# A change to a kernel

A Trainium2 kernel in raw Bass. Each change is traced through the code before it is run; then its result is given, and at the end why.

## The inputs

From the reference program:

~~~python
kernel_name = 'mk_macaron_d1_jaxref_r8_f9e9f6'
_drawn_inputs = setup_inputs
def setup_inputs(seed: int=0):
    np.random.seed(seed)
    _w = jnp.asarray
    def _L0_attn_setup():
        import jax, jax.numpy as jnp
        import numpy as np
        B, S, E = (4, 256, 128)
        HIDDEN = 128
        HEADS = 16
        key = jax.random.key(seed)
        k0, k1, k2, k3, k4 = jax.random.split(key, 5)
        inputs = jax.random.normal(k0, (B, S, E), dtype=jnp.float32)
        W_qkv = jax.random.normal(k1, (E, 3 * HIDDEN), dtype=jnp.float32) * 0.02
        b_qkv = jnp.zeros((3 * HIDDEN,), dtype=jnp.float32)
        W_out = jax.random.normal(k2, (HIDDEN, HIDDEN), dtype=jnp.float32) * 0.02
        b_out = jnp.zeros((HIDDEN,), dtype=jnp.float32)
        return {'inputs': inputs, 'W_qkv': W_qkv, 'b_qkv': b_qkv, 'W_out': W_out, 'b_out': b_out}
    _L0_attn_in = _L0_attn_setup()
    def _L0_ffn_setup():
        import jax, jax.numpy as jnp
        import numpy as np
        HIDDEN = 128
        MOE_FF = 64
        SHARED_FF = 352
        NUM_EXPERTS = 16
        TOP_K = 2
        NORM_TOPK = True
        key = jax.random.key(seed)
        ks = jax.random.split(key, 8)
        s = 0.02
        return {'layer_input': jax.random.normal(ks[0], (1, 256, HIDDEN), dtype=jnp.float32), 'gate_w': jax.random.normal(ks[1], (NUM_EXPERTS, HIDDEN), dtype=jnp.float32) * s, 'w_gate_up': jax.random.normal(ks[2], (NUM_EXPERTS, HIDDEN, 2 * MOE_FF), dtype=jnp.float32) * s, 'w_down': jax.random.normal(ks[3], (NUM_EXPERTS, MOE_FF, HIDDEN), dtype=jnp.float32) * s, 'shared_w_gate': jax.random.normal(ks[4], (SHARED_FF, HIDDEN), dtype=jnp.float32) * s, 'shared_w_up': jax.random.normal(ks[5], (SHARED_FF, HIDDEN), dtype=jnp.float32) * s, 'shared_w_down': jax.random.normal(ks[6], (HIDDEN, SHARED_FF), dtype=jnp.float32) * s, 'shared_gate_w': jax.random.normal(ks[7], (1, HIDDEN), dtype=jnp.float32) * s}
    _L0_ffn_in = _L0_ffn_setup()
    _d = {'L0_attn_inputs': _L0_attn_in['inputs'], 'L0_attn_W_qkv': _L0_attn_in['W_qkv'], 'L0_attn_b_qkv': _L0_attn_in['b_qkv'], 'L0_attn_W_out': _L0_attn_in['W_out'], 'L0_attn_b_out': _L0_attn_in['b_out'], 'L0_ffn_gate_w': _L0_ffn_in['gate_w'], 'L0_ffn_w_gate_up': _L0_ffn_in['w_gate_up'], 'L0_ffn_w_down': _L0_ffn_in['w_down'], 'L0_ffn_shared_w_gate': _L0_ffn_in['shared_w_gate'], 'L0_ffn_shared_w_up': _L0_ffn_in['shared_w_up'], 'L0_ffn_shared_w_down': _L0_ffn_in['shared_w_down'], 'L0_ffn_shared_gate_w': _L0_ffn_in['shared_gate_w']}
    _x0 = _d['L0_attn_inputs']
    _d['L0_attn_inputs'] = jax.random.normal(jax.random.fold_in(jax.random.key(seed), 1), (16, 256, 128), dtype=_x0.dtype)
    del _x0
    return _d
def setup_inputs(seed=0):
    import zlib
    import numpy as np
    out = dict(_drawn_inputs(seed))
    spreads = {'L0_attn_b_qkv': (0.0, 0.8), 'L0_attn_b_out': (0.0, 0.1)}
    factors = {'L0_attn_W_qkv': 7.103,
     'L0_attn_W_out': 6.207,
     'L0_ffn_gate_w': 8.0,
     'L0_ffn_w_gate_up': 8.0,
     'L0_ffn_w_down': 8.0,
     'L0_ffn_shared_w_gate': 8.0,
     'L0_ffn_shared_w_up': 8.0,
     'L0_ffn_shared_w_down': 8.0,
     'L0_ffn_shared_gate_w': 8.0}
    for name, (base, spread) in spreads.items():
        noise = np.random.default_rng([zlib.crc32(name.encode()), seed]).standard_normal(out[name].shape)
        drawn = base * np.exp(spread * noise) if base else spread * noise
        out[name] = jnp.asarray(drawn.astype(out[name].dtype))
    for name, factor in factors.items():
        out[name] = (out[name] * factor).astype(out[name].dtype)
    return out
~~~

## The kernel

This version passes the check below. Parts that the changes do not touch are left out, as marked.

~~~python
from contextlib import ExitStack
import concourse.bass as bass
from concourse import mybir
F32 = mybir.dt.float32
F32R = mybir.dt.float32r
U32 = mybir.dt.uint32
ALU = mybir.AluOpType
ACT = mybir.ActivationFunctionType
AX = mybir.AxisListType
P = 128
BATCH, SEQ, D = 16, 256, 128
TOK = BATCH * SEQ
NT = TOK // P
BT = 4
BLK = BT * P
NBLK = TOK // BLK
# ... lines 17 to 20 left out
NR = 18
# ... lines 22 to 28 left out
RG = 32
# ... lines 30 to 32 left out
OC = NR
# ... lines 34 to 37 left out
PIECES = ((0, OC), (OC, OC + CW), (OC + CW, OC + 3 * CW), (OC + 3 * CW, OC + 7 * CW), (OC + 7 * CW, OQ), (OQ, WC))
PIECE_OF_CHUNK = {0: 1, 1: 2, 3: 3, 7: 4}
PH = NBLK * NC
LAG = 4
NA, NH, NSG = 4, 4, 3
NX = 3
HS = 128
LB = 15
LP = LB + 5
# ... lines 47 to 60 stand in the diff
            return ctx.enter_context(nc.sbuf_tensor(name, shape, dt))
        def sem(name):
            return ctx.enter_context(nc.semaphore(name))
        def dram(name, shape):
            return nc.dram_tensor(name, shape, F32, kind="Internal").ap()
        ps = ctx.enter_context(nc.psum_tensor("ps", [P, 8 * BLK], F32))
        def bank(i):
            return ps[:, i * BLK:(i + 1) * BLK]
        G, H, Y, T, R, X = (0, 1), (2, 3), bank(4), bank(5), bank(6), bank(7)
# ... lines 70 to 73 left out
        identr = sb("identr", [P, P], F32R)
        mask_raw, maskr = sb("mask_raw", [P, 4 * P]), sb("maskr", [P, 4 * P], F32R)
# ... lines 76 to 81 left out
        xh, xl = sb("xh", [P, NX, BLK], F32R), sb("xl", [P, NX, BLK], F32R)
# ... lines 83 to 88 left out
        qo, ko = sb("qo", [P, NRING, SEQ], F32R), sb("ko", [P, NRING, SEQ], F32R)
# ... lines 90 to 99 left out
        after = sb("after", [P, BLK])
# ... lines 101 to 105 left out
        comb, combT = sb("comb", [P, BT, NR]), sb("combT", [NR, BLK])
# ... lines 107 to 112 left out
        lgs = sb("lgs", [P, BT * NR])
# ... lines 114 to 119 left out
        rm, rm3 = sb("rm", [P, 2, 32]), sb("rm3", [P, 2, 16, 3])
        mh, ml = sb("mh", [32, 2, P], F32R), sb("ml", [32, 2, P], F32R)
        c_d = dram("c_d", (2 * NBLK, NR, BLK))
# ... lines 123 to 134 left out
        st, ag, ve, rs, nm, xnd, xt, xhd, xld = [sem(k) for k in (
            "st", "ag", "ve", "rs", "nm", "xnd", "xt", "xhd", "xld")]
        lgp, tp, gapd, ti, tanh, thd, ohd, cmd, cbd, ct, cTd = [sem(k) for k in (
            "lgp", "tp", "gapd", "ti", "tanh", "thd", "ohd", "cmd", "cbd", "ct", "cTd")]
        lgd, sec = sem("lgd"), sem("sec")
        c_wr, c_rd = sem("c_wr"), (sem("c_rd0"), sem("c_rd1"))
        st2, ag2, ve2, rs2, nm2, xnd2, xt2, xhd2, xld2 = [sem(k) for k in (
            "st2", "ag2", "ve2", "rs2", "nm2", "xnd2", "xt2", "xhd2", "xld2")]
# ... lines 143 to 147 left out
        sn, fd, rmd, sc, ex, cz, pv, on = [sem(k) for k in ("sn", "fd", "rmd", "sc", "ex", "cz", "pv", "on")]
# ... lines 149 to 152 left out
        op, xup2, xq, xht, vone = [sem(k) for k in ("op", "xup2", "xq", "xht", "vone")]
# ... lines 154 to 159 left out
        def dve_stats_tile(e, r, t):
# ... lines 161 to 163 left out
            elif r - NBLK < NOUT:
                e.wait_ge(xup2, BT * (r - NBLK) + t + 1)
            else:
                e.wait_ge(xup2, BT * NOUT)
                e.wait_ge(xq, r - NBLK - NOUT + 1)
# ... lines 169 to 174 left out
            for t in range(BT):
                dve_stats_tile(e, r, t)
        def dve_aggr(e, r):
            e.wait_ge(st, r + 1)
            if r:
                e.wait_ge(ve, r)
            e.memset(spare[:, :], 0.0)
# ... lines 182 to 197 stand in the diff
        def act_xn_tile(e, r, t):
            if t == 0:
                e.wait_ge(nm, r + 1)
                if r:
                    e.wait_ge(xt, r)
            ins = e.activation(xn[:, t, :], xtile(r, t), ACT.Identity, bias=nmr[:, t:t + 1], scale=rstd[:, t:t + 1])
            if t == BT - 1:
                ins.then_inc(xnd, 1)
# ... lines 206 to 208 left out
        def pe_xt(e, r):
            e.wait_ge(xnd, r + 1)
            if r == 0:
                e.wait_ge(i_ld, 16)
            elif r < 4 or r >= NBLK:
                e.wait_ge(xld, r)
# ... lines 215 to 220 left out
            ins.then_inc(xt, 1)
        def act_xh(e, r):
            e.wait_ge(xt, r + 1)
            if r >= NX:
                e.wait_ge(h_up, NC * (r - NX + 1))
                e.wait_ge(lgp, r - NX + 1)
            e.activation(xh[:, r % NX, :], X, ACT.Copy).then_inc(xhd, 1)
        def dve_xl(e, r):
            e.wait_ge(xhd, r + 1)
            e.tensor_tensor(xl[:, r % NX, :], X, xh[:, r % NX, :].bitcast(F32), ALU.subtract).then_inc(xld, 1)
        def logits(e, o, r):
            for t in range(BT):
                cut, ot_ = slice(t * P, (t + 1) * P), o[:, t * NR:(t + 1) * NR]
                e.matmul(ot_, xh[:, r % NX, cut], wh[:, 0:NR], start=True, stop=False)
                e.matmul(ot_, xl[:, r % NX, cut], wh[:, 0:NR], start=False, stop=False)
                ins = e.matmul(ot_, xh[:, r % NX, cut], wl[:, 0:NR], start=False, stop=True)
            return ins
        def pe_logits(e, r):
            e.wait_ge(xld, r + 1)
# ... lines 240 to 245 left out
            logits(e, R, r).then_inc(lgp, 1)
        lg = lgs[:, :].rearrange("p (t n) -> p t n", n=NR)
# ... lines 248 to 251 left out
        def dve_logits(e, r):
            e.wait_ge(lgp, r + 1)
            e.tensor_copy(lgs[:, :], R[:, 0:BT * NR]).then_inc(lgd, 1)
        def dve_top_tile(e, r, t):
            if t == 0:
                e.wait_ge(lgd, r + 1)
                if r:
                    e.wait_ge(thd, r)
                e.tensor_copy(gap[:, :, 1:2], lg[:, :, GATE:GATE + 1])
            ins = e.max(top[:, t, :], lg[:, t, 0:EXPERTS])
            if t == BT - 1:
                ins.then_inc(tp, 1)
        def dve_top(e, r):
            for t in range(BT):
                dve_top_tile(e, r, t)
        def dve_index_tile(e, r, t):
            _, _, _, second = parts(r)
            if t == 0:
                e.wait_ge(tp, r + 1)
                e.tensor_copy(second, top[:, :, 1:2]).then_inc(sec, 1)
            ins = e.max_index(tidx[:, t, :], top[:, t, :], lg[:, t, 0:EXPERTS])
            if t == BT - 1:
                ins.then_inc(ti, 1)
                e.wait_ge(sec, r + 1)
                e.tensor_tensor(gap[:, :, 0:1], top[:, :, 0:1], second, ALU.subtract).then_inc(gapd, 1)
        def dve_index(e, r):
            for t in range(BT):
                dve_index_tile(e, r, t)
        def act_tanh(e, r):
            e.wait_ge(gapd, r + 1)
            if r:
                e.wait_ge(cmd, r)
                e.wait_ge(ct, r)
# ... lines 285 to 289 left out
            e.activation(wgt[:, :, 1:2], th[:, :, 0:1], ACT.Identity, scale=-0.5, bias=plus[:, 0:1])
            e.activation(comb[:, :, GATE:GATE + 1], th[:, :, 1:2], ACT.Identity, scale=0.5, bias=plus[:, 0:1]).then_inc(tanh, 1)
        def dve_onehot(e, r):
            one1, one2, _, _ = parts(r)
            e.wait_ge(ti, r + 1)
            io = iota[:, :].rearrange("p (t n) -> p t n", n=EXPERTS)
# ... lines 296 to 308 stand in the diff
        def pe_ct(e, r):
            e.wait_ge(cbd, r + 1)
            if r:
                e.wait_ge(cTd, r)
            if r == NBLK + 2:
                e.wait_ge(xq, 1)
            elif r >= 3:
                e.wait_ge(xup, r - 2)
            for t in range(BT):
                ins = e.transpose(T[0:NR, t * P:(t + 1) * P], comb[:, t, :], ident[:, :])
            ins.then_inc(ct, 1)
        def act_ct(e, r):
            e.wait_ge(ct, r + 1)
            if r:
                e.wait_ge(c_wr, 16 * r)
            e.activation(combT[:, :], T[0:NR, :], ACT.Copy).then_inc(cTd, 1)
        def sp_c_write(e, r):
            e.wait_ge(cTd, r + 1)
            e.dma_start(c_d[r], combT[:, :]).then_inc(c_wr, 16)
        def sp_c_read(e, r):
# ... lines 329 to 332 left out
            elif r == NBLK + 1:
                e.wait_ge(qcp, 32)
                e.wait_ge(kcp, 32)
            elif r >= 2:
# ... lines 337 to 346 left out
        def pe_gate(e, n):
            b, c = n // NC, n % NC
            w0 = OC + c * CW
            if c == 0:
                e.wait_ge(xld, b + 1)
            if b == 0 and c in PIECE_OF_CHUNK:
                e.wait_ge(w_lo[PIECE_OF_CHUNK[c]], 1)
            if n == PH:
                e.wait_ge(fd, HS)
            if n % PH >= 2:
                e.wait_ge(silu, n - 1)
            three(e, bank(G[n % 2]), w0 + OG, xh[:, b % NX, :], xl[:, b % NX, :], True, True).then_inc(g_up, 1)
        def pe_hidden(e, n):
# ... lines 360 to 365 left out
            three(e, bank(H[n % 2]), w0 + OU, xh[:, b % NX, :], xl[:, b % NX, :], True, True).then_inc(h_up, 1)
# ... lines 367 to 369 left out
        def pe_down(e, n):
            b, c = n // NC, n % NC
            e.wait_ge(lo, n + 1)
            if c == 0:
                if b:
                    e.wait_ge(yc, b)
                if b == NBLK:
                    e.wait_ge(ex, 4 * 64)
            three(e, Y, OC + c * CW + OD, ah[:, n % NH, :], al[:, n % NH, :], c == 0, c == NC - 1).then_inc(down, 1)
        def act_silu(e, n):
# ... lines 380 to 384 left out
            e.activation(sg[:, n % NSG, :], bank(G[n % 2]), ACT.Silu).then_inc(silu, 1)
        def act_hi(e, n):
# ... lines 387 to 389 left out
            e.activation(ah[:, n % NH, :], act[:, n % NA, :], ACT.Copy).then_inc(hi, 1)
        def dve_prod(e, n):
            e.wait_ge(silu, n + 1)
            e.wait_ge(h_up, n + 1)
            h = bank(H[n % 2])
            e.tensor_tensor(h, sg[:, n % NSG, :], h, ALU.mult).then_inc(prod, 1)
        def dve_scale(e, n):
# ... lines 397 to 404 left out
            e.tensor_tensor(act[:, n % NA, :], bank(H[n % 2]), C[:, b % 2, min(c, NPAIR), :], ALU.mult).then_inc(scaled, 1)
        def pool_lo(e, n):
# ... lines 407 to 409 left out
            e.tensor_tensor(al[:, n % NH, :], act[:, n % NA, :], ah[:, n % NH, :].bitcast(F32), ALU.subtract).then_inc(lo, 1)
        def act_y(e, b):
# ... lines 412 to 414 left out
            e.activation(y_sb[:, :], Y, ACT.Copy).then_inc(yc, 1)
        def pe_y(e, b):
            e.wait_ge(yc, b + 1)
            e.wait_ge(cTd, min(b + 3, NBLK) if b < NBLK else min(b + 3, 2 * NBLK))
            if b >= NBLK:
                e.wait_ge(xq, min(b - NBLK + 2, NBLK - NOUT))
# ... lines 421 to 432 left out
            ins.then_inc(st2, 1)
        def dve_aggr2(e, b):
            e.wait_ge(st2, b + 1)
            if b:
                e.wait_ge(ve2, b)
            e.memset(spare[:, :], 0.0)
# ... lines 439 to 454 stand in the diff
        def act_xn2(e, b):
            e.wait_ge(nm2, b + 1)
            if b:
                e.wait_ge(xt2, b)
            for t in range(BT):
                ins = e.activation(xn2[:, t, :], xtile(b, t), ACT.Identity, bias=nmr2[:, t:t + 1], scale=rstd2[:, t:t + 1])
            ins.then_inc(xnd2, 1)
        def pe_xt2(e, b):
            e.wait_ge(xnd2, b + 1)
            e.wait_ge(xld, min(b + 4, NBLK))
# ... lines 465 to 469 left out
        def act_xh2(e, b):
# ... lines 471 to 473 left out
            e.activation(xh2[:, :], X, ACT.Copy).then_inc(xhd2, 1)
        def dve_xl2(e, b):
            e.wait_ge(xhd2, b + 1)
            e.tensor_tensor(xl2[:, :], X, xh2[:, :].bitcast(F32), ALU.subtract).then_inc(xld2, 1)
# ... lines 478 to 497 left out
        def dve_ql(e, b):
            e.wait_ge(qhd, b + 1)
            e.scalar_tensor_tensor(ql[:, :], X, bq[:, 0:1], qh[:, :].bitcast(F32), ALU.add, ALU.subtract).then_inc(qld, 1)
# ... lines 501 to 505 left out
        def dve_kl(e, b):
            e.wait_ge(khd, b + 1)
            e.scalar_tensor_tensor(kl[:, :], R, bk[:, 0:1], kh[:, :].bitcast(F32), ALU.add, ALU.subtract).then_inc(kld, 1)
# ... lines 509 to 542 left out
        def act_q_order(e, k):
# ... lines 544 to 549 left out
            if k >= 6:
                e.wait_ge(sc, 8 * (k - 5))
            u, t0 = (2 * k) % NRING, (k % 4) * 2 * HT
            e.activation(qo[:, u:u + 2, :].rearrange("p u (b j t) -> p (u b) j t", b=2, t=8),
                         stage[b % 2][:, 0, :, t0:t0 + 2 * HT].rearrange("p j (k t) -> p k j t", t=8), ACT.Copy).then_inc(qcp, 1)
        def pool_k_order(e, k):
# ... lines 556 to 558 left out
            if k == 0:
                e.wait_ge(w_lo[5], 1)
            if k >= 6:
                e.wait_ge(sc, 8 * (k - 5))
            u, t0 = (2 * k) % NRING, (k % 4) * 2 * HT
            e.tensor_copy(ko[:, u:u + 2, :].rearrange("p u (b t j) -> p (u b) t j", b=2, j=NJ),
                          stage[b % 2][:, 1, :, t0:t0 + 2 * HT].rearrange("p j (k t) -> p k t j", t=8)).then_inc(kcp, 1)
# ... lines 566 to 573 stand in the diff
                e.wait_ge(qcp, a // 4 + 1)
                e.wait_ge(kcp, a // 4 + 1)
# ... lines 576 to 586 stand in the diff
            u, g0 = a // 2, 2 * (a % 2)
            o = rm3[:, (u // 4) % 2, :, :].rearrange("p (g u) c -> p g u c", g=4)[:, g0:g0 + 2, u % 4, :]
            src = ps[:, g0 * BLK:(g0 + 2) * BLK].rearrange("p (h c n) -> p h c n", h=2, n=P)[:, :, 0:3, :]
            return e.tensor_reduce(o, src, AX.X, ALU.max, negate=True)
# ... lines 591 to 598 stand in the diff
            e.tensor_copy(mh[:, q % 2, :], o[0:32, :]).then_inc(mhd, 1)
        def dve_ml(e, q, o):
            e.wait_ge(mhd, q + 1)
            e.tensor_tensor(ml[:, q % 2, :], o[0:32, :], mh[:, q % 2, :].bitcast(F32), ALU.subtract).then_inc(mld, 1)
        def act_max(e, q, l):
            e.wait_ge((mhd, mld)[l], q + 1)
            u, src = (4 * q) % NRING, (mh, ml)[l]
            e.dma_start(qo[KD + l::RG, u:u + 4, :].bitcast(F32), src[:, q % 2, :].bitcast(F32)).then_inc(mr[q % 2], 16)
        def pe_weight_mask(e, b):
            k = 2 * b
            if k >= 3:
                e.wait_ge(ex, k - 2)
            e.matmul(bank(4 + k % 3)[:, 0:2 * P], identr[:, :], maskr[:, 2 * P:4 * P], start=True, stop=False, skip_group_check=True)
        def pe_weights(e, b):
            u, g0 = b // 2, 2 * (b % 2)
# ... lines 614 to 617 left out
            for i in range(2):
                k, r = 2 * b + i, slice(RG * (g0 + i), RG * (g0 + i) + KM)
                if k >= 3 and g0 + i:
                    e.wait_ge(ex, k - 2)
                o = bank(4 + k % 3)[:, 0:3 * P].rearrange("p (c n) -> p c n", c=3)[:, 0:3:2, :]
                e.matmul(o, ko[r, s, 0:P], qo[r, s, :], start=(g0 + i > 0), stop=True,
                         skip_group_check=True, tile_position=(RG * (g0 + i), 0))
            for i in range(2):
                k, r = 2 * b + i, slice(RG * (g0 + i), RG * (g0 + i) + KM)
                e.matmul(bank(4 + k % 3)[:, P:2 * P], ko[r, s, P:2 * P], qo[r, s, P:2 * P], start=(g0 + i > 0), stop=True,
                         skip_group_check=True, tile_position=(RG * (g0 + i), 0)).then_inc(sc, 1)
        def weights_of(v, g):
            return prob[:, v % NPR, 9:12, :] if g == 0 else prob[:, v % NPR, g - 1:g + 6:3, :]
        def act_exp(e, k):
            v, g = k // 4, k % 4
            e.wait_ge(sc, k + 1)
# ... lines 634 to 638 left out
            e.activation(weights_of(v, g), bank(4 + k % 3)[:, 0:3 * P].rearrange("p (c n) -> p c n", c=3), ACT.Exp).then_inc(ex, 1)
        def pool_causal(e, v):
            e.wait_ge(ex, 4 * v + 4)
# ... lines 642 to 644 left out
        def pe_pv(e, v):
# ... lines 646 to 654 left out
            for part in range(2):
                for g in range(4):
                    o = O[RG * g:RG * g + VC, c0 + part * P:c0 + SEQ]
                    w = weights_of(v, g)[:, 0:3:2, :] if part == 0 else weights_of(v, g)[:, 1, :]
                    ins = e.matmul(o, vsb[:, b % 3, :, g * 16 + 2 * u + part], w, start=(part == 0), stop=(part == 1),
                                   skip_group_check=True, tile_position=(0, RG * g))
# ... lines 661 to 686 left out
        def dve_recip(e, b):
            e.wait_ge(s_rd, 16 * (b + 1))
            e.reciprocal(sums[:, :], sums[:, :]).then_inc(rcd, 1)
# ... lines 690 to 702 left out
        def act_sah(e, b):
# ... lines 704 to 706 left out
            e.activation(sah[:, :], sat[:, :], ACT.Copy).then_inc(sahd, 1)
        def pool_sal(e, b):
            e.wait_ge(sahd, b + 1)
            e.tensor_tensor(sal[:, :], sat[:, :], sah[:, :].bitcast(F32), ALU.subtract).then_inc(sald, 1)
        def out_tiles(b):
            return 4 * min(b, NOUT) + max(b - NOUT, 0)
        def pe_out_tile(e, o, b, t):
# ... lines 714 to 717 left out
            cut = slice(t * P, (t + 1) * P)
            e.matmul(o, ones[:, :], bo_h[:, :], start=True, stop=False)
            e.matmul(o, ones[:, :], bo_l[:, :], start=False, stop=False)
            e.matmul(o, sah[:, cut], wh[:, OO:OO + P], start=False, stop=False)
            e.matmul(o, sah[:, cut], wl[:, OO:OO + P], start=False, stop=False)
            return e.matmul(o, sal[:, cut], wh[:, OO:OO + P], start=False, stop=True)
        def dve_out_tile(e, o, b, t):
            return e.tensor_tensor(xtile(b, t), o, xtile(b, t), ALU.add)
        def pe_out_block(e, b):
            if b == NOUT:
                e.wait_ge(ex, 256)
            else:
                e.wait_ge(cTd, NBLK + b - NOUT + 2)
# ... lines 731 to 736 left out
        def spare_op(t):
            if t % 8 == 2 and t >= 10:
                return "max", (t - 10) // 8, 0
            for b in range(NOUT):
                if t - 16 * b in OUT_T:
                    return "out", b, OUT_T.index(t - 16 * b)
            for r in range(2):
                if t in XT_T[r]:
                    return "xt", NBLK + r, XT_T[r].index(t)
                if t == LG_T[r]:
                    return "logits", NBLK + r, 0
                if t in CT_T[r]:
                    return "ct", NBLK + r, CT_T[r].index(t)
# ... lines 750 to 755 stand in the diff
            if what == "max":
                e.wait_ge(rmd, b + 1)
                ins = e.transpose(o[0:32, :], rm[:, b % 2, :], ident[:, :])
                if t > HS:
                    ins.then_inc(sn, 1)
            if what == "out":
                pe_out_tile(e, o, b, k).then_inc(op, 1)
            if what == "xt":
                if k == 0:
                    e.wait_ge(xnd, b + 1)
# ... lines 766 to 771 stand in the diff
            if what == "ct":
                if k == 0:
                    e.wait_ge(cbd, b + 1)
# ... lines 775 to 795 stand in the diff
                    e.wait_ge(xht, 3 * (b - NBLK) + k + 1)
# ... lines 797 to 808 stand in the diff
            e.matmul(o, identr[:, :], maskr[:, :], start=True, stop=True)
        TEND = 2 * 63 + LP + 4
        def leads(n):
            b = n // NC
            return b + 2 if (b + 2) // NBLK == b // NBLK else None
        with nc.Block() as block:
            @block.tensor
            def _(e):
                def moe_step(n):
                    m, s = n // PH, n % PH
                    b, c = n // NC, n % NC
                    lead = leads(n)
# ... lines 821 to 833 left out
                    if m == 1 and b < NBLK + 4 and c == 2:
                        pe_out_block(e, b - NBLK + NOUT)
                    if c == 5:
                        if b % NBLK:
                            pe_y(e, b - 1)
                        if lead:
                            pe_xt(e, lead)
                    if c == 7 and lead:
                        pe_logits(e, lead)
# ... lines 843 to 854 left out
                for t in range(TEND):
# ... lines 856 to 870 left out
                    if 8 <= t < 14:
                        pe_keep_clock(e, Y)
                        pe_keep_clock(e, Y)
# ... lines 874 to 877 left out
                    if t == LB:
                        pe_k(e, NBLK - 1)
                        e.wait_ge(xup, NBLK)
                    if t == LB + 1:
                        pe_v(e, NBLK - 1)
                        e.wait_ge(kld, NBLK)
                    if 2 <= t < HS + 3:
                        e.wait_ge(fd, min(t - 1, HS))
                    if t < HS + 3:
                        pe_spare(e, t)
                    if t < HS:
                        pe_masks(e, t)
                    if 0 <= t - LB < HS and (t - LB) % 2 == 0:
                        pe_weight_mask(e, t - LB)
# ... lines 892 to 897 stand in the diff
                    if t == HS + 6:
# ... lines 899 to 906 stand in the diff
                        pe_hidden(e, PH + 1)
                for n in range(PH, 2 * PH):
                    moe_step(n)
                for n in range(2 * PH - LAG, 2 * PH):
                    pe_down(e, n)
                pe_y(e, 2 * NBLK - 1)
            @block.scalar
            def _(e):
                for i, (lo_t, hi_t) in enumerate(((0, 4), (4, 8), (8, 16), (16, 32))):
                    e.dma_start(x[:, lo_t:hi_t, :], x_in[lo_t * P:hi_t * P, :].rearrange("(t p) d -> p t d", p=P)).then_inc(x_ld[i], 16)
                def w_part(i):
                    cut = slice(*PIECES[i])
                    e.wait_ge(w_ld[i], 16)
                    if i < 5:
                        e.activation(wh[:, cut], raw[:, cut], ACT.Copy).then_inc(w_hi, 1)
                    else:
                        e.activation(wh[:, OQ:OK], raw[:, OQ:OK], ACT.Copy, scale=SCALE)
                        e.activation(wh[:, OK:], raw[:, OK:], ACT.Copy).then_inc(w_hi, 1)
                def consts():
                    e.wait_ge(c_ld, 16 * 5)
                    e.activation(bq[:, :], bq[:, :], ACT.Copy, scale=SCALE).then_inc(bias_ok, 1)
                    e.activation(maskr[:, :], mask_raw[:, :], ACT.Copy).then_inc(msk, 1)
                    e.activation(identr[:, :], ident[:, :], ACT.Copy).then_inc(msk, 1)
                    e.activation(bo_h[:, :], bo_raw[:, :], ACT.Copy).then_inc(bo_ok, 1)
                def moe_step(n):
                    m, s = n // PH, n % PH
                    b, c = n // NC, n % NC
                    lead = leads(n)
# ... lines 935 to 957 left out
                    if lead:
                        if c == 3:
                            act_xn(e, lead)
                        if c == 6:
                            act_xh(e, lead)
                        if c == 9:
                            act_tanh(e, lead)
# ... lines 965 to 985 left out
                for t in range(TEND):
# ... lines 987 to 999 left out
                        act_kh(e, NBLK - 1)
                    if t % 4 == 0 and t // 4 + 1 < 32:
                        act_q_order(e, t // 4 + 1)
                    for r in range(2):
                        if 0 <= t - XN_T[r] < BT:
                            act_xn_tile(e, NBLK + r, t - XN_T[r])
# ... lines 1006 to 1014 stand in the diff
                        if t % 8 == 3 + l and 0 <= (t - 11) // 8 < 16:
                            act_max(e, (t - 11) // 8, l)
                e.activation(spare2[:, 1:2], half[0:1, 0:1], ACT.Silu)
                for n in range(PH, 2 * PH):
                    moe_step(n)
                act_hi(e, 2 * PH - 2)
                act_hi(e, 2 * PH - 1)
                act_y(e, 2 * NBLK - 1)
            @block.vector
            def _(e):
                def w_part(i):
                    cut = slice(*PIECES[i])
                    e.wait_ge(w_hi, i + 1)
                    if i < 5:
                        e.tensor_tensor(wl[:, cut], raw[:, cut], wh[:, cut].bitcast(F32), ALU.subtract).then_inc(w_lo[i], 1)
                    else:
                        e.scalar_tensor_tensor(wl[:, OQ:OK], raw[:, OQ:OK], SCALE, wh[:, OQ:OK].bitcast(F32), ALU.mult, ALU.subtract)
                        e.tensor_tensor(wl[:, OK:], raw[:, OK:], wh[:, OK:].bitcast(F32), ALU.subtract).then_inc(w_lo[i], 1)
                def moe_step(n):
                    m, s = n // PH, n % PH
                    b, c = n // NC, n % NC
# ... lines 1036 to 1041 stand in the diff
                        w_part(5)
                        e.wait_ge(bo_ok, 1)
                        e.tensor_tensor(bo_l[:, :], bo_raw[:, :], bo_h[:, :].bitcast(F32), ALU.subtract).then_inc(bo_ok, 1)
                    if m == 0 and b >= 2:
                        if c == 0:
                            dve_xl2(e, b - 2)
                        if c == 2:
                            dve_ql(e, b - 2)
                        if c == 3:
# ... lines 1051 to 1058 stand in the diff
                        dve_x(e, b - 1)
                    if lead:
                        if c == 0:
# ... lines 1062 to 1069 stand in the diff
                            dve_logits(e, lead)
                            dve_top(e, lead)
                        if c == 8:
                            dve_index(e, lead)
# ... lines 1074 to 1104 stand in the diff
                w_part(2)
                route(1)
                for n in range(PH):
                    moe_step(n)
                for t in range(TEND):
                    if t == 1:
                        e.wait_ge(scaled, PH)
# ... lines 1112 to 1114 left out
                        dve_ql(e, NBLK - 2)
                    if t == 5:
                        dve_kl(e, NBLK - 2)
                    if t == 7:
                        dve_v(e, NBLK - 2)
                    if t == 8:
                        dve_x(e, NBLK - 1)
# ... lines 1122 to 1128 stand in the diff
                        dve_ql(e, NBLK - 1)
                    if t == 16:
                        dve_kl(e, NBLK - 1)
                    if t == 17:
# ... lines 1133 to 1167 stand in the diff
            @block.gpsimd
            def _(e):
                def moe_step(n):
                    m, s = n // PH, n % PH
                    b, c = n // NC, n % NC
                    if n == PH - 2:
                        pool_k_order(e, 0)
                    if s >= 2:
                        pool_lo(e, n - 2)
                    if n == 3:
                        cut = slice(*PIECES[4])
                        e.wait_ge(w_hi, 5)
                        e.tensor_tensor(wl[:, cut], raw[:, cut], wh[:, cut].bitcast(F32), ALU.subtract).then_inc(w_lo[4], 1)
                    if c == 2 and leads(n):
                        pool_rstd(e, leads(n))
                    if m == 0 and b >= 1 and c == 8:
                        pool_rstd2(e, b - 1)
# ... lines 1185 to 1196 left out
                pool_rstd(e, 0)
                e.memset(vsb[:, :, :, :], 1.0).then_inc(vone, 1)
                pool_rstd(e, 1)
# ... lines 1200 to 1204 left out
                pool_k_order(e, 2)
                pool_k_order(e, 3)
                pool_rstd2(e, NBLK - 1)
                pool_k_order(e, 4)
                pool_k_order(e, 5)
                for v in range(64):
# ... lines 1211 to 1223 stand in the diff
                pool_lo(e, 2 * PH - 1)
            @block.sync
            def _(e):
                def w_load(i):
                    cut = slice(*PIECES[i])
                    e.dma_start(raw[:, cut], w_in[:, cut]).then_inc(w_ld[i], 16)
# ... lines 1230 to 1258 left out
                for t in range(TEND + 12):
                    if 9 < t <= HS:
# ... lines 1261 to 1273 left out
                    for b in range(2, NBLK):
                        for i in range(8):
                            if t == 16 * (b - 2) + STAGE_T[i]:
                                sp_stage(e, b, i)
                    for b in range(NBLK):
                        if t == 16 * b + 36:
# ... lines 1280 to 1292 stand in the diff
                    if t == 134:
                        sp_c_read(e, NBLK)
                    if t == CT_T[1][3] + 2:
                        sp_c_write(e, NBLK + 1)
                    if t == 142:
                        sp_c_read(e, NBLK + 1)
# ... lines 1299 to 1310 left out
def kernel(**inputs):
# ... lines 1312 to 1328 left out
    w = _np.concatenate([
        f["ffn_gate_w"].T, f["ffn_shared_gate_w"].T, _np.zeros((D, NR - GATE - 1), _np.float32),
# ... lines 1331 to 1348 left out
~~~

## The check

Each version is built for the chip and then run in the instruction-level simulator with its race detector on. The run must end, and the outputs must be finite and agree with the reference within bounds. A version can fail by a data race, a semaphore race, a deadlock, NaN or inf, wrong values, a read of memory that it has not written, or a refusal by the build. The simulator fills memory that was never written with NaN and refuses most reads of bytes that still belong to an earlier tile.

## Change 1, to the kernel above

~~~diff
--- before.py
+++ after.py
@@ -47,14 +47,15 @@
 NRING = 12
 NPR = 4
 SP0 = 3 * P
-OUT_T = (60, 62, 64, 68)
+OUT_T = (61, 62, 65, 69)
 NOUT = 4
 STAGE_T = (10, 13, 14, 15, 16, 17, 21, 22)
-ST_T = ((61, 63, 65, 69), (77, 79, 81, 85))
-AG_T, XN_T, LG_T, TP_T, IX_T, TH_T, OH_T, WG_T = (71, 87), (75, 91), (87, 103), (88, 104), (92, 108), (96, 112), (97, 113), (99, 115)
-XT_T = ((79, 81, 83, 85), (95, 97, 99, 101))
-CT_T = ((105, 107, 109, 111), (117, 119, 121, 123))
-RS_U = (27, 35)
+ST_T = ((62, 65, 68, 70), (80, 81, 85, 90))
+AG_T, XN_T, TP_T, IX_T, OH_T, TH_T = (76, 92), (80, 96), (98, 114), (103, 118), (108, 124), (108, 123)
+XT_T = ((84, 86, 88, 92), (100, 102, 104, 108))
+LG_T = (96, 112)
+CT_T = ((116, 118, 120, 124), (132, 134, 136, 140))
+RS_U, WG_U = (31, 39), (48, 55)
 def layer(nc, x_in, w_in, bq_in, bk_in, bv_in, bout_in, ident_in, mask_in, iota_in, out):
     with ExitStack() as ctx:
         def sb(name, shape, dt=F32):
@@ -182,16 +183,13 @@
             for t in range(BT):
                 ins = e.bn_aggr(mv[:, t, :], stats[:, t, :])
             ins.then_inc(ag, 1)
-        def dve_veps(e, r):
+        def pool_rstd(e, r):
             e.wait_ge(ag, r + 1)
             if r:
-                e.wait_ge(nm, r)
+                e.wait_ge(xnd, r)
             e.tensor_scalar(veps[:, :], mv[:, :, 1], EPS, None, ALU.add)
             e.tensor_scalar(nmean[:, :], mv[:, :, 0], -1.0, None, ALU.mult).then_inc(ve, 1)
-        def pool_rstd(e, r):
             e.wait_ge(ve, r + 1)
-            if r:
-                e.wait_ge(xnd, r)
             e.tensor_tensor(rstd[:, :], veps[:, :], half[:, :], ALU.pow).then_inc(rs, 1)
             e.wait_ge(rs, r + 1)
             e.tensor_tensor(nmr[:, :], nmean[:, :], rstd[:, :], ALU.mult).then_inc(nm, 1)
@@ -296,13 +294,13 @@
             for one, k in ((one1, 0), (one2, 1)):
                 ins = e.tensor_tensor(one, io, tidx[:, :, k:k + 1].to_broadcast([P, BT, EXPERTS]), ALU.is_equal)
             ins.then_inc(ohd, 1)
-        def dve_com(e, r):
+        def weighted(e, r):
             one1, one2, com1, _ = parts(r)
             e.wait_ge(ohd, r + 1)
             e.wait_ge(tanh, r + 1)
             e.tensor_tensor(com1, one1, wgt[:, :, 0:1].to_broadcast([P, BT, EXPERTS]), ALU.mult)
             e.tensor_tensor(com2[:, :, :], one2, wgt[:, :, 1:2].to_broadcast([P, BT, EXPERTS]), ALU.mult).then_inc(cmd, 1)
-        def dve_comb(e, r):
+        def combined(e, r):
             _, _, com1, _ = parts(r)
             e.wait_ge(cmd, r + 1)
             e.tensor_tensor(comb[:, :, 0:EXPERTS], com1, com2[:, :, :], ALU.add).then_inc(cbd, 1)
@@ -439,16 +437,13 @@
             for t in range(BT):
                 ins = e.bn_aggr(mv2[:, t, :], stats2[:, t, :])
             ins.then_inc(ag2, 1)
-        def dve_veps2(e, b):
+        def pool_rstd2(e, b):
             e.wait_ge(ag2, b + 1)
             if b:
-                e.wait_ge(nm2, b)
+                e.wait_ge(xnd2, b)
             e.tensor_scalar(veps2[:, :], mv2[:, :, 1], EPS, None, ALU.add)
             e.tensor_scalar(nmean2[:, :], mv2[:, :, 0], -1.0, None, ALU.mult).then_inc(ve2, 1)
-        def pool_rstd2(e, b):
             e.wait_ge(ve2, b + 1)
-            if b:
-                e.wait_ge(xnd2, b)
             e.tensor_tensor(rstd2[:, :], veps2[:, :], half[:, :], ALU.pow).then_inc(rs2, 1)
             e.wait_ge(rs2, b + 1)
             e.tensor_tensor(nmr2[:, :], nmean2[:, :], rstd2[:, :], ALU.mult).then_inc(nm2, 1)
@@ -566,8 +561,8 @@
         def pe_masks(e, a):
             g0 = 2 * (a % 2)
             for i in range(2):
-                w = 2 + i
-                e.matmul(bank(g0 + i)[:, P:(1 + w) * P], identr[:, :], maskr[:, 0:w * P], start=True, stop=False, skip_group_check=True)
+                e.matmul(bank(g0 + i)[:, 0:3 * P].rearrange("p (c n) -> p c n", c=3)[:, 0:3:2, :], identr[:, :], maskr[:, 0:2 * P],
+                         start=True, stop=False, skip_group_check=True)
         def pe_scores(e, a):
             u, g0 = a // 2, 2 * (a % 2)
             if a % 4 == 0:
@@ -576,11 +571,11 @@
             s = u % NRING
             for i in range(2):
                 r = slice(RG * (g0 + i), RG * (g0 + i) + KD)
-                e.matmul(bank(g0 + i)[:, 0:2 * P], qo[r, s, P:2 * P], ko[r, s, :], start=False, stop=True,
+                e.matmul(bank(g0 + i)[:, P:3 * P], qo[r, s, P:2 * P], ko[r, s, :], start=False, stop=True,
                          skip_group_check=True, tile_position=(RG * (g0 + i), 0))
             for i in range(2):
                 r = slice(RG * (g0 + i), RG * (g0 + i) + KD)
-                ins = e.matmul(bank(g0 + i)[:, 2 * P:3 * P], qo[r, s, 0:P], ko[r, s, 0:P], start=False, stop=True,
+                ins = e.matmul(bank(g0 + i)[:, 0:P], qo[r, s, 0:P], ko[r, s, 0:P], start=False, stop=True,
                                skip_group_check=True, tile_position=(RG * (g0 + i), 0))
             ins.then_inc(sn, 1)
         def dve_max(e, a):
@@ -591,8 +586,7 @@
         def dve_pairs(e, q):
             o = rm[:, q % 2, :].rearrange("p (h b) -> p h b", b=2)
             e.wait_ge(fd, 8 * q + 8)
-            e.tensor_copy(o[:, :, 0], rm3[:, q % 2, :, 2])
-            e.tensor_tensor(o[:, :, 1], rm3[:, q % 2, :, 0], rm3[:, q % 2, :, 1], ALU.min).then_inc(rmd, 1)
+            e.tensor_tensor(o, rm3[:, q % 2, :, 0:2], rm3[:, q % 2, :, 0:3:2], ALU.min).then_inc(rmd, 1)
         def dve_mh(e, q, o):
             if q >= 2:
                 e.wait_ge(mr[q % 2], 32 * (q // 2))
@@ -750,6 +744,8 @@
             return None, 0, 0
         def spare_place(t):
             return bank(2 * (t % 2))[:, SP0:SP0 + P]
+        def ring_place(t):
+            return bank(4 + 2 * (t - LB) % 3)[:, SP0:SP0 + P]
         def pe_spare(e, t):
             what, b, k = spare_op(t)
             o = spare_place(t)
@@ -766,6 +762,11 @@
                 ins = e.transpose(o, xn[:, k, :], ident[:, :])
                 if k == BT - 1:
                     ins.then_inc(xt, 1)
+        def pe_ring_spare(e, t):
+            what, b, k = spare_op(t)
+            o = ring_place(t)
+            if what in ("logits", "ct"):
+                e.wait_ge(ex, 2 * (t - LB) - 2)
             if what == "logits":
                 e.wait_ge(xld, b + 1)
                 logits(e, o, b).then_inc(lgp, 1)
@@ -775,21 +776,16 @@
                 ins = e.transpose(o[0:NR, :], comb[:, k, :], ident[:, :])
                 if k == BT - 1:
                     ins.then_inc(ct, 1)
-        def dve_spare_first(e, t):
+        def dve_spare(e, t):
             what, b, k = spare_op(t)
             o, cut = spare_place(t), slice(k * P, (k + 1) * P)
             if what == "max":
                 dve_mh(e, b, o)
-            if what == "xt":
-                e.tensor_copy(xh[:, b % NX, cut], o).then_inc(xhd if k == BT - 1 else xht, 1)
-        def dve_spare_second(e, t):
-            what, b, k = spare_op(t)
-            o, cut = spare_place(t), slice(k * P, (k + 1) * P)
-            if what == "max":
                 dve_ml(e, b, o)
             if what == "out":
                 e.tensor_tensor(xtile(b, k), o, xtile(b, k), ALU.add).then_inc(xup2, 1)
             if what == "xt":
+                e.tensor_copy(xh[:, b % NX, cut], o).then_inc(xhd if k == BT - 1 else xht, 1)
                 if k == BT - 1:
                     e.wait_ge(xhd, b + 1)
                 else:
@@ -797,12 +793,17 @@
                 ins = e.tensor_tensor(xl[:, b % NX, cut], o, xh[:, b % NX, cut].bitcast(F32), ALU.subtract)
                 if k == BT - 1:
                     ins.then_inc(xld, 1)
+        def act_ring_spare(e, t):
+            what, b, k = spare_op(t)
+            o, cut = ring_place(t), slice(k * P, (k + 1) * P)
+            if what in ("logits", "ct"):
+                e.wait_ge(sc, 2 * (t - LB) + 1)
             if what == "logits":
-                e.tensor_copy(lgs[:, :], o[:, 0:BT * NR]).then_inc(lgd, 1)
+                e.activation(lgs[:, :], o[:, 0:BT * NR], ACT.Copy).then_inc(lgd, 1)
             if what == "ct":
                 if k == 0:
                     e.wait_ge(c_wr, 16 * b)
-                ins = e.tensor_copy(combT[:, cut], o[0:NR, :])
+                ins = e.activation(combT[:, cut], o[0:NR, :], ACT.Copy)
                 if k == BT - 1:
                     ins.then_inc(cTd, 1)
         def pe_keep_clock(e, o):
@@ -892,6 +893,7 @@
                     if t < HS:
                         pe_scores(e, t)
                     if 0 <= t - LB < HS:
+                        pe_ring_spare(e, t)
                         pe_weights(e, t - LB)
                     if t >= LP and (t - LP) % 2 == 0 and (t - LP) // 2 < 64:
                         pe_pv(e, (t - LP) // 2)
@@ -899,8 +901,10 @@
                         pe_gate(e, PH)
                     elif t == HS + 10:
                         pe_hidden(e, PH)
-                    elif HS + 1 <= t < HS + 14:
+                    elif HS <= t < HS + 14:
                         pe_keep_clock(e, bank(1))
+                        if t < HS + 2:
+                            pe_keep_clock(e, bank(1))
                     if t == HS + 14:
                         pe_gate(e, PH + 1)
                     elif t == HS + 18:
@@ -1006,9 +1010,10 @@
                         if t == TH_T[r]:
                             act_tanh(e, NBLK + r)
                     for b in range(NOUT + 1):
-                        if t == 16 * b + 54:
+                        if t == 16 * b + 56:
                             act_sah(e, b)
                     if 0 <= t - LB < HS:
+                        act_ring_spare(e, t)
                         act_exp(e, 2 * (t - LB))
                         act_exp(e, 2 * (t - LB) + 1)
                     for l in range(2):
@@ -1036,6 +1041,8 @@
                     lead = leads(n)
                     dve_prod(e, n)
                     dve_scale(e, n)
+                    if n == PH + 3:
+                        dve_recip(e, 7)
                     if n == 0:
                         w_part(3)
                     if n == 8:
@@ -1051,8 +1058,6 @@
                             dve_kl(e, b - 2)
                         if c == 4:
                             dve_v(e, b - 2)
-                    if n == PH + 3:
-                        dve_recip(e, 7)
                     if m == 1 and c == 3 and b < NBLK + 4:
                         dve_out_block(e, b - NBLK + NOUT)
                     if c == 6 and b % NBLK:
@@ -1062,8 +1067,6 @@
                             dve_stats(e, lead)
                         if c == 1:
                             dve_aggr(e, lead)
-                        if c == 2:
-                            dve_veps(e, lead)
                         if c == 6:
                             dve_xl(e, lead)
                         if c == 7:
@@ -1074,31 +1077,28 @@
                         if c == 9:
                             dve_onehot(e, lead)
                         if c == 10:
-                            dve_com(e, lead)
-                            dve_comb(e, lead)
+                            weighted(e, lead)
+                            combined(e, lead)
                     if m == 0 and b >= 1:
                         if c == 7:
                             dve_stats2(e, b - 1)
                         if c == 8:
                             dve_aggr2(e, b - 1)
-                            dve_veps2(e, b - 1)
                 def route(r):
                     dve_logits(e, r)
                     dve_top(e, r)
                     dve_index(e, r)
                     dve_onehot(e, r)
-                    dve_com(e, r)
-                    dve_comb(e, r)
+                    weighted(e, r)
+                    combined(e, r)
                 e.memset(comb[:, :, :], 0.0).then_inc(zo, 1)
                 dve_stats(e, 0)
                 dve_aggr(e, 0)
-                dve_veps(e, 0)
                 w_part(0)
                 dve_xl(e, 0)
                 w_part(1)
                 dve_stats(e, 1)
                 dve_aggr(e, 1)
-                dve_veps(e, 1)
                 e.wait_ge(k_ld, 16)
                 route(0)
                 dve_xl(e, 1)
@@ -1122,7 +1122,6 @@
                         dve_stats2(e, NBLK - 1)
                     if t == 9:
                         dve_aggr2(e, NBLK - 1)
-                        dve_veps2(e, NBLK - 1)
                     if t == 13:
                         dve_xl2(e, NBLK - 1)
                     if t == 15:
@@ -1133,35 +1132,29 @@
                         dve_v(e, NBLK - 1)
                     if t >= LP + 3 and (t - LP - 3) % 4 == 0 and (t - LP - 3) // 4 < 32:
                         dve_ot(e, (t - LP - 3) // 4)
+                    if t % 8 == 0 and 0 < t <= HS:
+                        dve_pairs(e, t // 8 - 1)
                     if t < HS:
                         e.wait_ge(sn, t + 1)
-                        dve_spare_first(e, t)
-                        dve_spare_second(e, t)
+                        dve_spare(e, t)
                         dve_max(e, t).then_inc(fd, 1)
-                        if t % 8 == 7:
-                            dve_pairs(e, t // 8)
                     if t == HS + 2:
                         e.wait_ge(sn, HS + 1)
-                        dve_spare_first(e, t)
-                        dve_spare_second(e, t)
+                        dve_spare(e, t)
                     for b in range(7):
-                        if t == 16 * b + 40:
+                        if t == 16 * b + 41:
                             dve_recip(e, b)
                     for r in range(2):
                         if t in ST_T[r]:
                             dve_stats_tile(e, NBLK + r, ST_T[r].index(t))
                         if t == AG_T[r]:
                             dve_aggr(e, NBLK + r)
-                            dve_veps(e, NBLK + r)
                         if 0 <= t - TP_T[r] < BT:
                             dve_top_tile(e, NBLK + r, t - TP_T[r])
                         if 0 <= t - IX_T[r] < BT:
                             dve_index_tile(e, NBLK + r, t - IX_T[r])
                         if t == OH_T[r]:
                             dve_onehot(e, NBLK + r)
-                        if t == WG_T[r]:
-                            dve_com(e, NBLK + r)
-                            dve_comb(e, NBLK + r)
                 for n in range(PH, 2 * PH):
                     moe_step(n)
                 dve_x(e, 2 * NBLK - 1)
@@ -1211,13 +1204,16 @@
                     pool_causal(e, v)
                     if v % 2 == 0 and v and (v + 10) // 2 < 32:
                         pool_k_order(e, (v + 10) // 2)
-                    if v % 8 == 1 and v >= 17:
+                    if v % 8 == 2 and v >= 18:
                         pool_norm(e, v // 8 - 2)
-                    if v % 8 == 3 and v >= 19 and v // 8 - 2 <= NOUT:
+                    if v % 8 == 4 and v >= 20 and v // 8 - 2 <= NOUT:
                         pool_sal(e, v // 8 - 2)
                     for r in range(2):
                         if v == RS_U[r]:
                             pool_rstd(e, NBLK + r)
+                        if v == WG_U[r]:
+                            weighted(e, NBLK + r)
+                            combined(e, NBLK + r)
                 for n in range(PH, 2 * PH):
                     moe_step(n)
                 pool_lo(e, 2 * PH - 2)
@@ -1280,13 +1276,13 @@
                             sp_sums_read(e, b)
                         if t == 16 * b + 37:
                             sp_s_write(e, b)
-                        if t == 16 * b + 41:
+                        if t == 16 * b + 44:
                             sp_r_write(e, b)
                         if t == 16 * b + 42 and b < 6:
                             sp_sat_read(e, b)
-                        if t == 16 * b + 45 and b < 7:
+                        if t == 16 * b + 47 and b < 7:
                             sp_r_read(e, b)
-                        if t == 16 * b + 46 and b + 3 < NBLK:
+                        if t == 16 * b + 50 and b + 3 < NBLK:
                             sp_v_read(e, b + 3)
                     if t == CT_T[0][3] + 2:
                         sp_c_write(e, NBLK)
~~~

### Trace

1. Hunks in order.
- Constants: new OUT_T, ST_T, AG/XN/TP/IX/OH/TH, XT_T, LG_T, CT_T, RS_U; WG_T (DVE) becomes WG_U (Pool).
- `dve_veps` folds into `pool_rstd`: mv, veps, nmean; sems ag, ve, xnd. `dve_veps2` folds into `pool_rstd2` the same way.
- `dve_com`/`dve_comb` become engine-neutral `weighted`/`combined`: sems cmd, cbd.
- `pe_masks`/`pe_scores`: new column layout in banks 0-3.
- `dve_pairs`: one op, moved to t % 8 == 0.
- `ring_place`, `pe_ring_spare`, `act_ring_spare`: logits and ct move to columns 384:512 of banks 4-6; lgs and combT are now written by ACT.
- Two DVE spare functions merge; keep_clock on bank 1 starts at HS.
- Timetable moves: act_sah, dve_recip, pool_norm, pool_sal, the SP transfers.

2. Does `spare_op` still give every t one job? "max" takes t % 8 == 2. OUT gives 61,62,65,69 plus 0,16,32,48. XT gives 84,86,88,92 and 100,102,104,108. LG is 96,112. CT is 116,118,120,124 and 132,134,136,140. None is 2 mod 8. Subtracting 16b from each XT, LG and CT entry never lands in OUT_T (116-48=68, which left the tuple). No job is shadowed. CT's last, 140, is under LB+HS=143, so `pe_ring_spare` still runs.

3. Moved rstd work. Are mv and nmean protected? `dve_aggr` waits `ve >= r`, now incremented by Pool after its second read of mv. Pool waits `ag` first. nmean's old reader is the `nmr` op on Pool; `e.wait_ge(xnd, r)` implies nm reached r, so that read is complete. veps is read only after `ve >= r+1`. Operands are SBUF `sb` statistics with immediates, legal on Pool. Each partition stays with its own core. The `2` version has the same waits. At startup DVE's aggr(1) waits ve 1, from pool_rstd(0), which needs only ag 1. No cycle.

4. Statistics timetable. t=62 needs xup2 1 (61); 65 needs 2 (62); 68 needs 3 (65); 70 needs 4 (69). Second block: 80 needs 5 (77), 81 needs 6 (78), 85 needs 7 (81), 90 needs 8 (85). AG at 76; Pool v=31 needs ex 128, ACT t=78; XN starts at 80. Second: AG 92, v=39 needs ex 160 (t=94), XN 96. XT at 84 waits xnd from ACT t=83; act_xn at 96 waits xt from PE t=92. Every producer is earlier.

5. Score layout. The masks write blocks 0 and 2 with `start=True`. By the PSUM page of the Trainium skill, that clears the written bits of the whole bank in the written quadrants, so block 1 starts clear. The first score matmul writes 128:384: block 1 (second queries, first keys) overwrites, block 2 (the diagonal) adds to its mask. The second writes 0:128, adding to mask block 0. Formerly mask block 0 went to the second diagonal and block 1 to the first; they are now exchanged. Both cover a within-tile causal diagonal under the old layout, so they should be equal; the lines building mask_in are left out. The strided output with a flat 256-wide moving operand has the form `pe_weights` prints: 256 elements on each side.

6. Pair maxima. rm3 c0 is the first query tile, c1 and c2 the second. `0:2` gives (c0,c1), `0:3:2` gives (c0,c2); the min gives (c0, min(c1,c2)). The old pair was (c2, min(c0,c1)) in the old layout, so the meaning agrees. At t=8, q=0 waits fd 8, done at t=7. At t=128, q=15 waits fd 128. PE transposes pair q at t=8q+10, two later; for q=15 that is 130, where DVE waits sn 129. rm's previous reader two pairs back is covered by sn already waited.

7. Ring place: is the bank free, and does PE overwrite it early? k=2(t-LB); precedence makes the bank 4+(k%3), the same as `pe_weights`. Every ring t has t-LB odd (81, 97, 101 ... 125), so no weight mask has been laid there first, and both weight groups use `start=True` into columns 0:384. PE waits ex >= k-2, so exp(k-3), the last reader, is finished. ACT waits sc >= k+1, after PE's last write to that bank for k, then reads columns 384:512, then runs exp(k). The next write to the bank is k+3, after ex >= k+1, and ScalarE is strict FIFO by the skill's PSUM page. The spare accumulations end before the weights clear bits, and clearing leaves data. No collision remains.

8. lgs is now written by ACT. At t=112, could DVE still read block NBLK's logits? It reads them until IX 106. ACT waits sc 195 from PE t=112, which first waited fd 111, so DVE t=110 has passed. TP starts at 98 and 114 after lgd. combT at t=132 waits c_wr 16·9: SP writes at t=126 after ACT t=124.

9. The tightest wait: `act_tanh(NBLK+1)` at ACT t=123 needs ct >= NBLK+1, incremented by PE at t=124, later in time. Does PE reach it? At that point ACT has finished t=122, so ex = 2·107+2 = 216. PE t=123 needs ex 214 and 215. PE t=124 needs fd 123 (DVE t=122), qcp 32 (ACT t=120) and kcp 32 (Pool v=52, ex 212). Its ring wait is 2·109-2 = 216, exactly met, and it stands before `pe_weights`. ct then fires and ACT resumes. The pv at t=122 is v=51, needing ex 208. The cycle does not close.

10. Pool routing. v=48 needs ex 196 (t=112), ohd and tanh from t=108; CT starts at 116. v=55 needs ex 224 (t=126), ohd from 124, tanh from 123; CT at 132. May DVE overwrite one1 or one2 while Pool reads them? IX 118 waits sn 119, which follows PE's cbd wait at 116, after both Pool ops. comb's old readers are held by ct inside act_tanh, and wgt by cmd. `parts` is left out; if its late views were PSUM, Pool could not use them, but banks 4-6 serve the ring and an SBUF `after` of 512 columns exists. cmd, cbd and lgd have two producers, yet the increments are ordered through ohd, tanh and sc.

11. Output chain for b=0: recip 41, r_write 44, r_read 47, pool_norm v=18 (ex 76, t=52), act_sah 56, pool_sal v=20 (ex 84, t=56), out 61. For the next block act_sah at 72 follows the last out tile at 69. v_read(3) at 50 precedes pv v=24 at t=68. SP's c_write at 126 depends on nothing SP does later. The inner waits of r_write, r_read and v_read are left out.

12. keep_clock at t=128 writes bank 1, last read by dve_max(126); PE waited fd 127 in that iteration. Max 127 reads banks 2 and 3. The spare at 130 is bank 0. Clear.

13. Weighing: no fault follows from printed lines. The riskiest new access is the ring-bank spare, closed by `e.wait_ge(ex, 2 * (t - LB) - 2)` with the sc wait before ACT's read; the tightest order is the tanh/ct pair, met exactly at 216. Residual risk lies in the unseen helpers. The forecast is a pass.

Verdict before the run: it passes the check (chance of passing: 82 in 100).

### Result

The version passed the check. It also gave the right result on a Trainium2 chip.

## Why change 1 passed

A near version failed with a data race:

~~~text
PsumBankConflict: PSUM bank conflict (core 0): Activation READ(ps) and the earlier DVE READ(ps) both use PSUM bank 2, partitions 0-31, and nothing orders them: the earlier instruction is DVE instruction #664 and engine Activation is only synchronized with DVE instructions through #658.
Prior Instruction I-9239 : DVE TensorReduce wait:S[sn]>=84 out=[dt.float32@rm3_set+27:[[96, 128], [12, 2], [1, 3]]] in=[dt.float32@ps_set+1024:[[4096, 128], [512, 2], [128, 3], [1, 128]]] op=AluOpType.max axis=AxisListType.X negate=True  update:S[fd]++1
[cut]
~~~

From that version to this one (the hunks that bear on the fault; 11 others are left out):

~~~diff
--- before.py
+++ after.py
@@ -51,10 +51,10 @@
 NOUT = 4
 STAGE_T = (10, 13, 14, 15, 16, 17, 21, 22)
-ST_T = ((62, 65, 68, 70), (78, 81, 84, 86))
-AG_T, XN_T, TP_T, IX_T, TH_T, OH_T, WG_T = (73, 89), (78, 94), (97, 113), (100, 116), (102, 118), (102, 118), (105, 121)
-XT_T = ((83, 84, 87, 91), (99, 100, 103, 104))
-LG_T = (95, 108)
-CT_T = ((107, 111, 112, 115), (123, 124, 127, 128))
-RS_U = (29, 37)
+ST_T = ((62, 65, 68, 70), (80, 81, 85, 90))
+AG_T, XN_T, TP_T, IX_T, OH_T, TH_T = (76, 92), (80, 96), (98, 114), (103, 118), (108, 124), (108, 123)
+XT_T = ((84, 86, 88, 92), (100, 102, 104, 108))
+LG_T = (96, 112)
+CT_T = ((116, 118, 120, 124), (132, 134, 136, 140))
+RS_U, WG_U = (31, 39), (48, 55)
 def layer(nc, x_in, w_in, bq_in, bk_in, bv_in, bout_in, ident_in, mask_in, iota_in, out):
     with ExitStack() as ctx:
@@ -745,4 +745,6 @@
         def spare_place(t):
             return bank(2 * (t % 2))[:, SP0:SP0 + P]
+        def ring_place(t):
+            return bank(4 + 2 * (t - LB) % 3)[:, SP0:SP0 + P]
         def pe_spare(e, t):
             what, b, k = spare_op(t)
@@ -761,4 +763,9 @@
                 if k == BT - 1:
                     ins.then_inc(xt, 1)
+        def pe_ring_spare(e, t):
+            what, b, k = spare_op(t)
+            o = ring_place(t)
+            if what in ("logits", "ct"):
+                e.wait_ge(ex, 2 * (t - LB) - 2)
             if what == "logits":
                 e.wait_ge(xld, b + 1)
@@ -778,14 +785,18 @@
             if what == "out":
                 e.tensor_tensor(xtile(b, k), o, xtile(b, k), ALU.add).then_inc(xup2, 1)
-        def act_spare(e, t):
+            if what == "xt":
+                e.tensor_copy(xh[:, b % NX, cut], o).then_inc(xhd if k == BT - 1 else xht, 1)
+                if k == BT - 1:
+                    e.wait_ge(xhd, b + 1)
+                else:
+                    e.wait_ge(xht, 3 * (b - NBLK) + k + 1)
+                ins = e.tensor_tensor(xl[:, b % NX, cut], o, xh[:, b % NX, cut].bitcast(F32), ALU.subtract)
+                if k == BT - 1:
+                    ins.then_inc(xld, 1)
+        def act_ring_spare(e, t):
             what, b, k = spare_op(t)
-            o, cut = spare_place(t), slice(k * P, (k + 1) * P)
-            if what in ("xt", "logits", "ct"):
-                if t < HS:
-                    e.wait_ge(sn, t + 1)
-                else:
-                    e.wait_ge(ct, b + 1)
-            if what == "xt":
-                e.activation(xh[:, b % NX, cut], o, ACT.Copy).then_inc(xhd if k == BT - 1 else xht, 1)
+            o, cut = ring_place(t), slice(k * P, (k + 1) * P)
+            if what in ("logits", "ct"):
+                e.wait_ge(sc, 2 * (t - LB) + 1)
             if what == "logits":
                 e.activation(lgs[:, :], o[:, 0:BT * NR], ACT.Copy).then_inc(lgd, 1)
@@ -796,13 +807,4 @@
                 if k == BT - 1:
                     ins.then_inc(cTd, 1)
-        def dve_xl_tile(e, r, k):
-            o, cut = spare_place(XT_T[r - NBLK][k]), slice(k * P, (k + 1) * P)
-            if k == BT - 1:
-                e.wait_ge(xhd, r + 1)
-            else:
-                e.wait_ge(xht, 3 * (r - NBLK) + k + 1)
-            ins = e.tensor_tensor(xl[:, r % NX, cut], o, xh[:, r % NX, cut].bitcast(F32), ALU.subtract)
-            if k == BT - 1:
-                ins.then_inc(xld, 1)
         def pe_keep_clock(e, o):
             e.matmul(o, identr[:, :], maskr[:, :], start=True, stop=True)
@@ -892,4 +894,5 @@
                         pe_scores(e, t)
                     if 0 <= t - LB < HS:
+                        pe_ring_spare(e, t)
                         pe_weights(e, t - LB)
                     if t >= LP and (t - LP) % 2 == 0 and (t - LP) // 2 < 64:
@@ -1011,8 +1014,7 @@
                             act_sah(e, b)
                     if 0 <= t - LB < HS:
+                        act_ring_spare(e, t)
                         act_exp(e, 2 * (t - LB))
                         act_exp(e, 2 * (t - LB) + 1)
-                    if t < HS + 3:
-                        act_spare(e, t)
                     for l in range(2):
                         if t % 8 == 3 + l and 0 <= (t - 11) // 8 < 16:
~~~

The rule, stated by the Trainium skill's PSUM page and enforced by the message: two engines may not use one PSUM bank and quadrant unordered, even when both only read.

The danger is the borrowed columns 384:512. Banks 0-3 are read by DVE's `dve_max`, so without a further semaphore only DVE may read spares there. This version keeps that: `dve_spare` does "max", "out" and "xt", ahead of `dve_max(e, t)` on one queue. "logits" and "ct" move to `ring_place`, banks 4-6, whose scores ACT reads in `act_exp`, so one engine reads both. PE enters after `e.wait_ge(ex, 2 * (t - LB) - 2)`, and ACT reads after `e.wait_ge(sc, 2 * (t - LB) + 1)`.

The near version had ACT read spares in banks 0 and 2: `act_spare` waited `sn` at t + 1, just what DVE waited for. Its `XT_T` began at 83, so `spare_place(83)` is bank 2, and `dve_max(83)` reads from column 1024, banks 2 and 3. The message names that DVE reduce with `sn` >= 84. The Activation instruction is cut off, but it is likely the "xt" copy at t = 83. Neither waits for the other.

The trace in hindsight. The forecast was right. Step 7 decided it: bank 4 + k % 3, ex >= k - 2 and sc >= k + 1 recount correctly, and ACT is the reader of both spare and scores. It did not spell out that "xt" stays on DVE, here in bank 0, which is the other half of the protection. Step 9 recounts: ex is 216 after ACT's t = 122, and the wait at PE's t = 124 is 216. Steps 5, 10 and 11 rested partly on left-out lines: the mask, the `parts` views and the DMA helpers. The pass settles those doubts for this version, and the chip run gave the right result.

To carry over. When a PSUM bank's unused columns are lent to another job, check that the engine reading the loan is the one reading the rest of the bank, or that a semaphore orders the two; a shared wait on the producer does not.
